# A change to a kernel

A Trainium2 kernel in raw Bass. Each change is traced through the code before it is run; then its result is given, and at the end why.

## The inputs

The reference program's inputs, by name, type and shape:

~~~text
L0_attn_hidden_states: float32 [8, 256, 256]
L0_attn_Wq: float32 [256, 256]
L0_attn_Wk: float32 [64, 256]
L0_attn_Wv: float32 [64, 256]
L0_attn_Wo: float32 [256, 256]
L0_ffn_gate_w: float32 [16, 256]
L0_ffn_expert_bias: float32 [16]
L0_ffn_w1: float32 [16, 256, 176]
L0_ffn_w2: float32 [16, 176, 256]
L0_ffn_w3: float32 [16, 256, 176]
L0_ffn_sw1: float32 [256, 352]
L0_ffn_sw2: float32 [352, 256]
L0_ffn_sw3: float32 [256, 352]
L0_c: float32 [8, 256]
L0_wmod: float32 [256, 1536]
~~~

## The kernel

This version passes the check below. Parts that the changes do not touch are left out, as marked.

~~~python
from contextlib import ExitStack
import numpy as np
import concourse.bass as bass
from concourse import mybir
ALU = mybir.AluOpType
ACT = mybir.ActivationFunctionType
AX = mybir.AxisListType
F32 = mybir.dt.float32
F32R = mybir.dt.float32r
BF16 = mybir.dt.bfloat16
U32 = mybir.dt.uint32
P = 128
B, S, HID = 8, 256, 256
QT = S // P
NT = B * QT
KC = HID // P
H, KV, D = 8, 2, 32
REP = H // KV
QKV = (H + 2 * KV) * D
NG = H + 2 * KV
WINDOW = 64
SOFTCAP = 30.0
Q_SCALE = 256.0
THETA = 1000000.0
SCORE_TO_TANH = Q_SCALE / float(np.sqrt(np.float32(D))) / SOFTCAP
MASKED_P = float(np.exp(np.float32(-SOFTCAP)))
LN_EPS, QK_EPS = 1e-5, 1e-6
E, INTER, TOPK, G, TOPK_G = 16, 176, 4, 4, 2
EG = E // G
SHARED = 2
NE = E + SHARED
HA = 112
HB = INTER - HA
HW = INTER + HB
GE = 3
SLOTS = 2 * GE
NG_E = NE // GE
UNITS = GE * NT
FAR = 1e30
K1, K0, SC = 128, 192, 320
PC = 384
# ... lines 42 to 58 left out
def build(nc, a, out):
    with ExitStack() as whole:
        def sb(name, shape, dt=F32, ctx=whole):
            return ctx.enter_context(nc.sbuf_tensor(name, shape, dt))
        mod_rows = nc.dram_tensor("mod_rows", [B, 4, HID], F32, kind="Internal").ap()
# ... lines 64 to 68 left out
        ident = sb("ident", [P, P])
        w = named({
# ... lines 71 to 81 left out
            "raw_in": whole.enter_context(nc.semaphore("w_raw_in")),
            "high_done": whole.enter_context(nc.semaphore("w_high_done")),
            "low_done": whole.enter_context(nc.semaphore("w_low_done")),
# ... lines 85 to 88 left out
def load_expert(sp, a, w, e):
    after(sp, w.low_done, 4 * e)
    for dst, src in ((w.w13_raw, "w13"), (w.w2a_raw, "w2a"), (w.w2b_raw, "w2b")):
        sp.dma_start(dst[:], a[src][bass.ds(e, 1)].rearrange("o p c -> p (o c)")).then_inc(w.raw_in, 16)
def split_expert(pool, w, e, slot):
# ... lines 94 to 100 left out
    pool.wait_ge(w.high_done, 3 * e + 3)
    pool.tensor_tensor(d13l, w.w13_raw[:], d13h.bitcast(F32), ALU.subtract).then_inc(w.low_done, 1)
    pool.tensor_tensor(d2l, w.w2a_raw[:], d2h.bitcast(F32), ALU.subtract).then_inc(w.low_done, 1)
    pool.tensor_tensor(d2b, w.w2b_raw[:], w.w2b_r[:].bitcast(F32), ALU.subtract).then_inc(w.low_done, 1)
    pool.wait_ge(w.low_done, 4 * e + 3)
    pool.tensor_tensor(w.tick[:, 1:2], w.tick_src[:], w.tick_src[:], ALU.mult)
    pool.tensor_copy(w.w2b[0:HB, bass.ds(slot, 1)].rearrange("p o n -> p (o n)"), w.w2b_raw[0:HB]).then_inc(w.low_done, 1)
def named(semaphores):
    return type("Semaphores", (), semaphores)
def after(eng, sem, count):
    if not (isinstance(count, int) and count <= 0):
        eng.wait_ge(sem, count)
def attention(nc, a, mod_rows, x1, h2h, h2l, gate_t, ident, w):
    with ExitStack() as ctx:
        def sb(name, shape, dt=F32):
            return ctx.enter_context(nc.sbuf_tensor(name, shape, dt))
        def sem(name):
            return ctx.enter_context(nc.semaphore(name))
        wqkv = sb("wqkv", [P, KC, QKV])
        wqkvh = sb("wqkvh", [P, KC, QKV], F32R)
        wqkvl = sb("wqkvl", [P, KC, QKV], F32R)
        wo = sb("wo", [P, KC, HID])
        woh = sb("woh", [P, KC, HID], F32R)
        wol = sb("wol", [P, KC, HID], F32R)
# ... lines 125 to 128 left out
        ct_silu = sb("ct_silu", [P, KC, B])
        mod_cols = sb("mod_cols", [P, 4, B])
        rows = sb("rows", [B, 4, HID])
        rows_neg = sb("rows_neg", [B, 2, HID])
        rows_sign = sb("rows_sign", [B, 2, HID])
        mask_f = sb("mask_f", [P, SC])
        mask = sb("mask", [P, SC], BF16)
        ident_b = sb("ident_b", [P, P], BF16)
# ... lines 137 to 162 left out
        probs = sb("probs", [P, 2, REP, PC])
        assert 2 * REP * PC == KC * 6 * HID
        wmod = probs[:].rearrange("p g r c -> p (g r c)").rearrange("p (c n) -> p c n", c=KC)
# ... lines 166 to 178 left out
        sc_ps = ctx.enter_context(nc.psum_tensor("sc_ps", [P, REP, 512], F32))
        tp = ctx.enter_context(nc.psum_tensor("tp", [P, KC, S], F32))
        qkv_ps = ctx.enter_context(nc.psum_tensor("qkv_ps", [P, QT, 512], F32))
        pv = ctx.enter_context(nc.psum_tensor("pv", [P, 512], F32))
# ... lines 183 to 203 left out
        def _(sp):
            sp.dma_start(ct[:], a["ct"]).then_inc(s.c_in, 16)
            sp.dma_start(wmod, a["wmod"]).then_inc(s.wmod_in, 16)
            def load_x(b):
                src = a["x"][2 * b:2 * b + 2].rearrange("b (t p) h -> p (b t) h", p=P)
                sp.dma_start(x1[:, 2 * b * QT:(2 * b + 2) * QT], src).then_inc(x_in[b], 16)
            def load_mod(b, p):
                if not (isinstance(b, int) and b < 2):
                    sp.wait_ge(s.h2_done, b - 1)
                src = mod_rows[bass.ds(b, 1), 0:3].rearrange("o r h -> o (r h)").to_broadcast([P, 3 * HID])
                sp.dma_start(mod[:, p].rearrange("p r h -> p (r h)"), src).then_inc(mod_in[p], 16)
            load_x(0)
            load_expert(sp, a, w, 0)
            sp.dma_start(ident[:], a["ident"]).then_inc(s.w_in, 16)
            sp.dma_start(wqkv[:], a["wqkv"]).then_inc(s.w_in, 16)
            sp.dma_start(rope[:], a["rope"]).then_inc(s.w_in, 16)
            sp.dma_start(mask_f[:], a["mask"]).then_inc(s.w_in, 16)
            sp.dma_start(wo[:], a["wo"]).then_inc(s.wo_in, 16)
            sp.dma_start(wgate[:], a["wgate"]).then_inc(s.wo_in, 16)
            for b in range(1, B // 2):
                load_x(b)
            sp.wait_ge(s.rows_done, 2)
            sp.dma_start(mod_rows.rearrange("b r h -> b (r h)"), rows[:].rearrange("b r h -> b (r h)")).then_inc(s.rows_stored, 16)
            sp.wait_ge(s.rows_stored, 16)
            load_mod(0, 0)
            load_mod(1, 1)
            with sp.Fori(1, B // 2) as i:
                for p in range(2):
                    load_expert(sp, a, w, i * 2 + p - 1)
                    load_mod(i * 2 + p, p)
        @block.gpsimd
        def _(pool):
            pool.memset(minus_half[:], -0.5).then_inc(s.pool_consts, 1)
            pool.memset(masked[:], MASKED_P).then_inc(s.pool_consts, 1)
            pool.memset(v[:, :, :, :, D:D + 1], 1.0).then_inc(s.pool_consts, 1)
            pool.memset(w.tick_src[:], 0.0).then_inc(s.pool_consts, 1)
            def first_rstd(b):
                pool.wait_ge(s.var_eps, b + 1)
                pool.tensor_tensor(rstd[:], veps[:], minus_half[:, 0:QT], ALU.pow).then_inc(s.rstd_done, 1)
            def rotate_sin(b):
                pool.wait_ge(s.qkv_done, b + 1)
                after(pool, s.rot_done, b)
                half = D // 2
                for t in range(QT):
                    src = qkv[:, t, 0:(H + KV) * D].rearrange("p (g d) -> p g d", d=D)
                    dst = rsin[:, t].rearrange("p (g d) -> p g d", d=D)
                    for lo, frm in ((0, half), (half, 0)):
                        tab = rope[:, 1, t, lo:lo + half].unsqueeze(1).to_broadcast([P, H + KV, half])
                        pool.tensor_tensor(dst[:, :, lo:lo + half], src[:, :, frm:frm + half], tab, ALU.mult).then_inc(s.rsin_done, 1)
            def group_rstd(b):
                pool.wait_ge(s.rn_eps, b + 1)
                pool.tensor_tensor(rn[:], meansq[:], minus_half[:], ALU.pow).then_inc(s.rn_done, 1)
            def normed_v(b, p):
                after(pool, s.pv_mm, 2 * b - 2)
                pool.wait_ge(s.rn_done, b + 1)
                for t in range(QT):
                    pool.tensor_tensor(
                        v[:, p, t, :, 0:D], qkv[:, t, (H + KV) * D:].rearrange("p (g d) -> p g d", d=D),
                        rn[:, t * NG + H + KV:(t + 1) * NG].unsqueeze(2).to_broadcast([P, KV, D]), ALU.mult).then_inc(s.v_done, 1)
            def step(b, p, lead=False, here=False, lag=False):
                if lead and isinstance(b, int) and b < 0:
                    pool.wait_ge(s.pool_consts, 4)
                    first_rstd(0)
                    pool.wait_ge(s.cols_mm, 1)
                    pool.wait_ge(s.rows_mm, 1)
                    pool.memset(probs[:, :, :, SC:PC], MASKED_P).then_inc(s.probs_set, 1)
                    pool.wait_ge(s.w_in, 64)
                if lead:
                    rotate_sin(b + 1)
                if lag:
                    pool.wait_ge(s.var2_eps, b)
                    pool.tensor_tensor(rstd2[:], veps2[:], minus_half[:, 0:QT], ALU.pow).then_inc(s.rstd2_done, 1)
                if lead:
                    group_rstd(b + 1)
                    normed_v(b + 1, 1 - p)
                    if not (isinstance(b, int) and b == B - 2):
                        first_rstd(b + 2)
                if lag:
                    pool.wait_ge(s.h2t_done, b)
                    pool.wait_ge(s.h2h_done, b)
                    high, low = (x[:, bass.ds(b - 1, 1)].rearrange("p o c q -> p (o c q)") for x in (h2h, h2l))
                    pool.tensor_tensor(low, h2t[:].rearrange("p c q -> p (c q)"), high.bitcast(F32), ALU.subtract).then_inc(s.h2l_done, 1)
                if here and not (isinstance(b, int) and b >= SLOTS):
                    split_expert(pool, w, b, b)
            batches(pool, step)
        @block.scalar
        def _(act):
            act.wait_ge(s.c_in, 16)
            act.activation(ct_tanh[:], ct[:], ACT.Tanh, scale=0.5).then_inc(s.ct_tanh_done, 1)
            act.wait_ge(s.rows_mm, 1)
            act.activation(rows[:].rearrange("b r h -> b (r h)")[:, 0:512], sc_ps[0:B, 0, :], ACT.Copy).then_inc(s.rows_copied, 1)
            act.activation(rows[:].rearrange("b r h -> b (r h)")[:, 512:1024], sc_ps[0:B, 1, :], ACT.Copy).then_inc(s.rows_copied, 1)
            act.wait_ge(s.w_in, 64)
            act.activation(wqkvh[:], wqkv[:], ACT.Copy).then_inc(s.wqkvh_done, 1)
            act.activation(mask[:], mask_f[:], ACT.Copy).then_inc(s.mask_set, 1)
            act.activation(ident_b[:], ident[:], ACT.Copy).then_inc(s.mask_set, 1)
            act.wait_ge(s.wo_in, 32)
            act.activation(woh[:], wo[:], ACT.Copy).then_inc(s.woh_done, 1)
            act.wait_ge(s.cols_done, 2)
            def modulated(b):
                act.wait_ge(s.xhat_t, b + 1)
                after(act, s.htl_done, b)
                after(act, s.qkv_mm, b)
                for c in range(KC):
                    scale, shift = (mod_cols[:, 2 * r + c, bass.ds(b, 1)] for r in (1, 0))
                    act.activation(ht[:, c], tp[:, c], ACT.Identity, scale=scale, bias=shift).then_inc(s.ht_done, 1)
                    act.activation(hth[:, c], tp[:, c], ACT.Identity, scale=scale, bias=shift).then_inc(s.hth_done, 1)
            def copy_qkv(b):
                act.wait_ge(s.qkv_mm, b + 1)
                after(act, s.q_done, b)
                after(act, s.k_done, b * QT * KV)
                after(act, s.v_done, b * QT)
                act.activation(qkv[:], qkv_ps[:, :, 0:QKV], ACT.Copy).then_inc(s.qkv_done, 1)
            def square(b):
                act.wait_ge(s.centered, b + 1)
                after(act, s.sumsq_done, b)
                act.activation(squares[:], qkv[:], ACT.Square).then_inc(s.squared, 1)
            def copy_qkt(b, p):
                after(act, s.scores_mm, 2 * b - 2)
                act.wait_ge(s.k_t, b + 1)
                act.activation(kt[:, p].rearrange("p g q -> p (g q)"), qkv_ps[:, 0, :], ACT.Copy).then_inc(s.kt_done, 1)
                act.wait_ge(s.q_t, b + 1)
                act.activation(qt[:, p], tp[:], ACT.Copy).then_inc(s.qt_done, 1)
            def cap(b, g):
                n = b * 2 + g
                act.wait_ge(s.scores_mm, n + 1)
                after(act, s.probs_done, n)
                act.activation(capped[:], sc_ps[:, :, 0:SC], ACT.Tanh, scale=SCORE_TO_TANH).then_inc(s.tanh_done, 1)
            def exps(b, g):
                n = b * 2 + g
                act.wait_ge(s.tanh_done, n + 1)
                act.wait_ge(s.pool_consts, 4)
                act.wait_ge(s.probs_set, 1)
                after(act, s.pv_mm, 2 * b)
                act.activation(probs[:, g, :, 0:SC], capped[:], ACT.Exp, scale=SOFTCAP).then_inc(s.probs_done, 1)
            def step(b, p, lead=False, here=False, lag=False):
                if lead:
                    modulated(b + 1)
                if here:
                    cap(b, 0)
                    exps(b, 0)
                if lead:
                    copy_qkv(b + 1)
                if lag:
                    act.wait_ge(s.attn_t, b)
                    after(act, s.wo_mm, b - 1)
                    act.activation(oth[:], tp[:], ACT.Copy).then_inc(s.oth_done, 1)
                if here:
                    cap(b, 1)
                if lead:
                    square(b + 1)
                if here:
                    exps(b, 1)
                if lag:
                    act.wait_ge(s.h2_t, b)
                    after(act, s.logits_mm, b - 1)
                    after(act, s.h2l_done, b - 1)
                    act.activation(h2t[:], tp[:], ACT.Copy).then_inc(s.h2t_done, 1)
                    act.activation(h2h[:, bass.ds(b - 1, 1)].rearrange("p o c q -> p (o c q)"), tp[:].rearrange("p c q -> p (c q)"),
                                   ACT.Copy).then_inc(s.h2h_done, 1)
                if lead:
                    copy_qkt(b + 1, 1 - p)
                if lag:
                    act.wait_ge(s.logits_mm, b)
                    act.activation(gate_t[:, bass.ds(b * 2 - 2, QT)], pv[:, 0:QT * E].rearrange("p (t e) -> p t e", e=E),
                                   ACT.Tanh, scale=0.5).then_inc(s.gate_done, 1)
            batches(act, step)
        @block.vector
        def _(dve):
            def gate_dve():
                dve.memset(tick[:], 0.0)
            dve.wait_ge(s.ct_tanh_done, 1)
            dve.tensor_scalar(ct_tanh[:], ct_tanh[:], 0.5, 0.5, ALU.mult, ALU.add).then_inc(s.consts_set, 1)
            dve.wait_ge(s.consts_set, 1)
            dve.tensor_tensor(ct_silu[:], ct_tanh[:], ct[:], ALU.mult).then_inc(s.ct_silu_done, 1)
            dve.wait_ge(s.cols_mm, 1)
            cols = pv[:, 0:4 * B].rearrange("p (m b) -> p m b", b=B)
            dve.tensor_copy(mod_cols[:, 0:2], cols[:, 0:2]).then_inc(s.cols_done, 1)
            dve.tensor_scalar(mod_cols[:, 2:4], cols[:, 2:4], 1.0, None, ALU.add).then_inc(s.cols_done, 1)
            dve.wait_ge(s.rows_copied, 2)
            dve.tensor_scalar(rows[:, 2], rows[:, 2], 1.0, None, ALU.add).then_inc(s.rows_done, 1)
            gates = rows[:, 0:4:3]
            dve.tensor_scalar(rows_neg[:], gates, -1.0, None, ALU.mult).then_inc(s.rows_neg_done, 1)
            dve.tensor_scalar(rows_sign[:], gates, 0.0, None, ALU.is_ge).then_inc(s.rows_sign_done, 1)
            dve.wait_ge(s.rows_neg_done, 1)
            dve.tensor_tensor(rows_neg[:], rows_neg[:], gates, ALU.max).then_inc(s.rows_neg_done, 1)
            dve.wait_ge(s.rows_sign_done, 1)
            dve.tensor_scalar(rows_sign[:], rows_sign[:], 2.0, -1.0, ALU.mult, ALU.add).then_inc(s.rows_sign_done, 1)
            dve.wait_ge(s.rows_neg_done, 2)
            dve.wait_ge(s.rows_sign_done, 2)
            dve.scalar_tensor_tensor(out=gates, in0=rows_neg[:], scalar=0.25, in1=rows_sign[:], op0=ALU.max, op1=ALU.mult).then_inc(s.rows_done, 1)
            dve.wait_ge(s.wqkvh_done, 1)
            dve.tensor_tensor(wqkvl[:], wqkv[:], wqkvh[:].bitcast(F32), ALU.subtract).then_inc(s.wqkvl_done, 1)
            dve.wait_ge(s.woh_done, 1)
            dve.tensor_tensor(wol[:], wo[:], woh[:].bitcast(F32), ALU.subtract).then_inc(s.wol_done, 1)
            def layernorm1_stats(b):
                if isinstance(b, int):
                    if b % 2 == 0:
                        dve.wait_ge(x_in[b // 2], 16)
                        gate_dve()
                else:
                    for n in range(1, B // 2):
                        dve.wait_ge(x_in[n], 16)
                    gate_dve()
                for t in range(QT):
                    dve.bn_stats(stats[:, t], x1[:, bass.ds(b * 2 + t, 1)]).then_inc(s.stats_done, 1)
                dve.wait_ge(s.stats_done, 2 * b + 2)
                gate_dve()
                for t in range(QT):
                    dve.bn_aggr(mv[:, t], stats[:, t]).then_inc(s.mv_done, 1)
                dve.wait_ge(s.mv_done, 2 * b + 2)
                dve.tensor_scalar(veps[:], mv[:, :, 1], LN_EPS, None, ALU.add).then_inc(s.var_eps, 1)
            def layernorm1_apply(b):
                after(dve, s.xhat_t, b)
                dve.wait_ge(s.rstd_done, b + 1)
                for t in range(QT):
                    dve.tensor_scalar(xhat[:, t], x1[:, bass.ds(b * 2 + t, 1)].rearrange("p o h -> p (o h)"), mv[:, t, 0:1], rstd[:, t:t + 1],
                                      ALU.subtract, ALU.mult).then_inc(s.xhat_done, 1)
            def rotate_cos(b):
                dve.wait_ge(s.qkv_done, b + 1)
                for t in range(QT):
                    tab = rope[:, 0, t].unsqueeze(1).to_broadcast([P, H + KV, D])
                    dve.tensor_tensor(rcos[:, t].rearrange("p (g d) -> p g d", d=D), qkv[:, t, 0:(H + KV) * D].rearrange("p (g d) -> p g d", d=D),
                                      tab, ALU.mult).then_inc(s.rcos_done, 1)
            groups = qkv[:].rearrange("p t (g d) -> p (t g) d", d=D)
            def centre(b):
                dve.wait_ge(s.rcos_done, (b + 1) * QT)
                dve.wait_ge(s.rsin_done, (b + 1) * 2 * QT)
                dve.tensor_tensor(qkv[:, :, 0:(H + KV) * D], rcos[:], rsin[:], ALU.add).then_inc(s.rot_done, 1)
                dve.wait_ge(s.rot_done, b + 1)
                dve.tensor_reduce(sums[:], groups, AX.X, ALU.add).then_inc(s.sums_done, 1)
                dve.wait_ge(s.sums_done, b + 1)
                dve.scalar_tensor_tensor(out=groups, in0=sums[:].unsqueeze(2).to_broadcast([P, QT * NG, D]), scalar=-1.0 / D, in1=groups,
                                         op0=ALU.mult, op1=ALU.add).then_inc(s.centered, 1)
            def mean_square(b):
                dve.wait_ge(s.squared, b + 1)
                dve.tensor_reduce(sumsq[:], squares[:].rearrange("p t (g d) -> p (t g) d", d=D), AX.X, ALU.add).then_inc(s.sumsq_done, 1)
                dve.wait_ge(s.sumsq_done, b + 1)
                dve.tensor_scalar(meansq[:], sumsq[:], 1.0 / D, QK_EPS, ALU.mult, ALU.add).then_inc(s.rn_eps, 1)
            def normed_q(b):
                dve.wait_ge(s.rn_done, b + 1)
                after(dve, s.q_t, b)
                dve.tensor_tensor(qn[:].rearrange("p t (g d) -> p t g d", d=D), qkv[:, :, 0:H * D].rearrange("p t (g d) -> p t g d", d=D),
                                  rn[:].rearrange("p (t g) -> p t g", g=NG)[:, :, 0:H].unsqueeze(3).to_broadcast([P, QT, H, D]),
                                  ALU.mult).then_inc(s.q_done, 1)
            def normed_k(b):
                after(dve, s.k_t, b)
                for t in range(QT):
                    for c in range(KV):
                        dve.tensor_scalar(kn[:, t, c], qkv[:, t, (H + c) * D:(H + c + 1) * D].unsqueeze(1).to_broadcast([P, REP, D]),
                                          rn[:, t * NG + H + c:t * NG + H + c + 1], None, ALU.mult).then_inc(s.k_done, 1)
            def normalise(b, g):
                n = b * 2 + g
# ... lines 457 to 463 left out
                dve.tensor_tensor(attn[:, :, g * REP * D:(g + 1) * REP * D].rearrange("p t (h d) -> p t h d", d=D), o[:, :, :, 0:D],
                                  rden[:].unsqueeze(3).to_broadcast([P, QT, REP, D]), ALU.mult).then_inc(s.attn_done, 1)
            def residual(b, p):
                dve.wait_ge(s.wo_mm, b + 1)
                dve.wait_ge(mod_in[p], 8 * (b - p) + 16)
                dve.tensor_tensor(gated[:], qkv_ps[:, 1].rearrange("p (t h) -> p t h", t=QT), mod[:, p, 0:1].to_broadcast([P, QT, HID]), ALU.mult)\
                    .then_inc(s.gated_done, 1)
                dve.wait_ge(s.gated_done, b + 1)
                x1_b = x1[:, bass.ds(b * 2, QT)]
                dve.tensor_tensor(x1_b, gated[:], x1_b, ALU.add).then_inc(s.x1_done, 1)
            def layernorm2(b):
                dve.wait_ge(s.x1_done, b + 1)
                gate_dve()
                for t in range(QT):
                    dve.bn_stats(stats2[:, t], x1[:, bass.ds(b * 2 + t, 1)]).then_inc(s.stats2_done, 1)
                dve.wait_ge(s.stats2_done, 2 * b + 2)
                gate_dve()
                for t in range(QT):
                    dve.bn_aggr(mv2[:, t], stats2[:, t]).then_inc(s.mv2_done, 1)
                dve.wait_ge(s.mv2_done, 2 * b + 2)
                dve.tensor_scalar(veps2[:], mv2[:, :, 1], LN_EPS, None, ALU.add).then_inc(s.var2_eps, 1)
            def normed2(b):
                after(dve, s.scaled2_done, b)
                dve.wait_ge(s.rstd2_done, b + 1)
                for t in range(QT):
                    dve.tensor_scalar(xhat2[:, t], x1[:, bass.ds(b * 2 + t, 1)].rearrange("p o h -> p (o h)"), mv2[:, t, 0:1], rstd2[:, t:t + 1],
                                      ALU.subtract, ALU.mult).then_inc(s.xhat2_done, 1)
            def modulate(b, p):
                dve.wait_ge(s.xhat2_done, (b + 1) * QT)
                dve.tensor_tensor(scaled2[:], xhat2[:], mod[:, p, 2:3].to_broadcast([P, QT, HID]), ALU.mult).then_inc(s.scaled2_done, 1)
                dve.wait_ge(s.scaled2_done, b + 1)
                after(dve, s.h2_t, b)
                dve.tensor_tensor(h2b[:], scaled2[:], mod[:, p, 1:2].to_broadcast([P, QT, HID]), ALU.add).then_inc(s.h2_done, 1)
            def step(b, p, lead=False, here=False, lag=False):
                if lead:
                    if isinstance(b, int) and b < 0:
                        layernorm1_stats(0)
                        layernorm1_apply(0)
                    dve.wait_ge(s.ht_done, (b + 2) * KC)
                    dve.wait_ge(s.hth_done, (b + 2) * KC)
                    after(dve, s.qkv_mm, b + 1)
                    dve.tensor_tensor(htl[:], ht[:], hth[:].bitcast(F32), ALU.subtract).then_inc(s.htl_done, 1)
                if lead:
                    rotate_cos(b + 1)
                if lag:
                    dve.wait_ge(s.oth_done, b)
                    after(dve, s.wo_mm, b - 1)
                    dve.tensor_tensor(otl[:], tp[:], oth[:].bitcast(F32), ALU.subtract).then_inc(s.otl_done, 1)
                if lead:
                    centre(b + 1)
                if lag:
                    residual(b - 1, 1 - p)
                    layernorm2(b - 1)
                if lead:
                    mean_square(b + 1)
                if lag:
                    normed2(b - 1)
                    modulate(b - 1, 1 - p)
                if here:
                    normalise(b, 0)
                if lead:
                    if not (isinstance(b, int) and b == B - 2):
                        layernorm1_stats(b + 2)
                    normed_q(b + 1)
                    normed_k(b + 1)
                    if not (isinstance(b, int) and b == B - 2):
                        layernorm1_apply(b + 2)
                if here:
                    normalise(b, 1)
            batches(dve, step)
        @block.tensor
        def _(pe):
            pe.wait_ge(s.ct_silu_done, 1)
            pe.wait_ge(s.wmod_in, 16)
            for m in range(4):
                for k in range(KC):
                    mm = pe.matmul(pv[:, m * B:(m + 1) * B], wmod[:, k, m * P:(m + 1) * P], ct_silu[:, k], start=(k == 0), stop=(k == KC - 1))
            mm.then_inc(s.cols_mm, 1)
            for m in range(2):
                for k in range(KC):
                    mm = pe.matmul(sc_ps[0:B, m], ct_silu[:, k], wmod[:, k, 512 + m * 512:1024 + m * 512], start=(k == 0), stop=(k == KC - 1))
            mm.then_inc(s.rows_mm, 1)
            def split3(out_ap, xh, xl, wh, wl):
                n = len(xh)
                for k in range(n):
                    pe.matmul(out_ap, xh[k], wh[k], start=(k == 0), stop=False)
                    pe.matmul(out_ap, xh[k], wl[k], start=False, stop=False)
                    mm = pe.matmul(out_ap, xl[k], wh[k], start=False, stop=(k == n - 1))
                return mm
            def turn_xhat(b):
                pe.wait_ge(s.xhat_done, (b + 1) * QT)
                if isinstance(b, int) and b == 0:
                    pe.wait_ge(s.w_in, 64)
                else:
                    pe.wait_ge(s.qt_done, b)
                for t in range(QT):
                    for c in range(KC):
                        mm = pe.transpose(tp[:, c, t * P:(t + 1) * P], xhat[:, t, c * P:(c + 1) * P], ident[:])
                mm.then_inc(s.xhat_t, 1)
            def project(b):
                pe.wait_ge(s.htl_done, b + 1)
                pe.wait_ge(s.hth_done, (b + 1) * KC)
                if isinstance(b, int) and b == 0:
                    pe.wait_ge(s.wqkvl_done, 1)
                else:
                    pe.wait_ge(s.kt_done, b)
                    after(pe, s.gated_done, b - 2)
                for t in range(QT):
                    mm = split3(qkv_ps[:, t, 0:QKV], [hth[:, c, t * P:(t + 1) * P] for c in range(KC)], [htl[:, c, t * P:(t + 1) * P] for c in range(KC)],
                                [wqkvh[:, c] for c in range(KC)], [wqkvl[:, c] for c in range(KC)])
                mm.then_inc(s.qkv_mm, 1)
            def turn_qk(b, lag):
                pe.wait_ge(s.k_done, (b + 1) * QT * KV)
                pe.wait_ge(s.qkv_done, b + 1)
                for t in range(QT):
                    for c in range(KV):
                        mm = pe.transpose(qkv_ps[:, 0, c * S + t * P:c * S + (t + 1) * P], kn[:, t, c].rearrange("p r d -> p (r d)"), ident[:])
                mm.then_inc(s.k_t, 1)
                pe.wait_ge(s.q_done, b + 1)
                pe.wait_ge(s.ht_done, (b + 1) * KC)
# ... lines 584 to 587 left out
                for t in range(QT):
                    for c in range(KV):
                        mm = pe.transpose(tp[:, c, t * P:(t + 1) * P], qn[:, t, c * P:(c + 1) * P], ident[:])
                mm.then_inc(s.q_t, 1)
            def scores(b, p, g):
                n = b * 2 + g
                if g == 0:
                    pe.wait_ge(s.qt_done, b + 1)
                    pe.wait_ge(s.kt_done, b + 1)
                if isinstance(b, int) and n == 0:
                    pe.wait_ge(s.rows_copied, 2)
                else:
                    pe.wait_ge(s.tanh_done, n)
                pe.wait_ge(s.mask_set, 2)
                for j in range(REP):
                    pe.matmul(sc_ps[:, j, 0:SC], ident_b[:], mask[:], start=True, stop=False, skip_group_check=True)
                for j in range(REP):
                    r = slice(j * D, (j + 1) * D)
                    pe.matmul(sc_ps[:, j, 0:K1], kt[r, p, g, P:S], qt[r, p, g, P:S], start=False, stop=False, skip_group_check=True, tile_position=(j * D, 0))
                for j in range(REP):
                    r = slice(j * D, (j + 1) * D)
                    mm = pe.matmul(sc_ps[:, j, K1:SC], kt[r, p, g, 0:P], qt[r, p, g, 0:K0], start=False, stop=True, skip_group_check=True, tile_position=(j * D, 0))
                mm.then_inc(s.scores_mm, 1)
            def weigh(b, p, g):
                n = b * 2 + g
                o = pv[:, 0:QT * REP * (D + 1)].rearrange("p (t h d) -> p t h d", t=QT, h=REP)
                pe.wait_ge(s.probs_done, n + 1)
                pe.wait_ge(s.pool_consts, 4)
                pe.wait_ge(s.probs_set, 1)
                if g == 0:
                    pe.wait_ge(s.v_done, (b + 1) * QT)
                    if isinstance(b, int) and b == 0:
                        pe.wait_ge(s.cols_done, 2)
                    after(pe, s.gate_done, b - 1)
                else:
                    pe.wait_ge(s.attn_done, n)
                pe.matmul(o[:, 0], masked[:], v[:, p, 1, g].unsqueeze(1).to_broadcast([P, REP, D + 1]), start=True, stop=False, skip_group_check=True)
                for j in range(REP):
                    pe.matmul(o[:, 0, j], probs[:, g, j, P:2 * P], v[:, p, 0, g], start=False, stop=True, skip_group_check=True)
                for j in range(REP):
                    pe.matmul(o[:, 1, j], probs[:, g, j, 2 * P:3 * P], v[:, p, 0, g], start=True, stop=False, skip_group_check=True)
                    mm = pe.matmul(o[:, 1, j], probs[:, g, j, 0:P], v[:, p, 1, g], start=False, stop=True, skip_group_check=True)
                mm.then_inc(s.pv_mm, 1)
            def step(b, p, lead=False, here=False, lag=False):
                if lead:
                    turn_xhat(b + 1)
                if here:
                    scores(b, p, 0)
                if lead:
                    project(b + 1)
                if lag:
                    pe.wait_ge(s.attn_done, 2 * b)
                    if lead:
                        pe.wait_ge(s.ht_done, (b + 2) * KC)
                        pe.wait_ge(s.hth_done, (b + 2) * KC)
                    else:
                        pe.wait_ge(s.qt_done, B)
                        pe.wait_ge(s.h2t_done, b - 1)
                        pe.wait_ge(s.h2h_done, b - 1)
                    for t in range(QT):
                        for c in range(KC):
                            mm = pe.transpose(tp[:, c, t * P:(t + 1) * P], attn[:, t, c * P:(c + 1) * P], ident[:])
                    mm.then_inc(s.attn_t, 1)
                if here:
                    scores(b, p, 1)
                if lag:
                    pe.wait_ge(s.otl_done, b)
                    pe.wait_ge(s.oth_done, b)
                    pe.wait_ge(s.wol_done, 1)
                    if lead:
                        pe.wait_ge(s.qkv_done, b + 2)
                    else:
                        after(pe, s.gated_done, b - 1)
                    for t in range(QT):
                        mm = split3(qkv_ps[:, 1, t * HID:(t + 1) * HID], [oth[:, c, t * P:(t + 1) * P] for c in range(KC)],
                                    [otl[:, c, t * P:(t + 1) * P] for c in range(KC)], [woh[:, c] for c in range(KC)], [wol[:, c] for c in range(KC)])
                    mm.then_inc(s.wo_mm, 1)
                if here:
                    weigh(b, p, 0)
                    weigh(b, p, 1)
                if lag:
                    pe.wait_ge(s.h2_done, b)
                    pe.wait_ge(s.otl_done, b)
                    for t in range(QT):
                        for c in range(KC):
                            mm = pe.transpose(tp[:, c, t * P:(t + 1) * P], h2b[:, t, c * P:(c + 1) * P], ident[:])
                    mm.then_inc(s.h2_t, 1)
                if lead:
                    turn_qk(b + 1, lag)
                if lag:
                    pe.wait_ge(s.h2t_done, b)
                    if here:
                        pe.wait_ge(s.attn_done, 2 * b + 2)
                    else:
                        pe.wait_ge(s.gate_done, b - 1)
                    for t in range(QT):
                        for c in range(KC):
                            mm = pe.matmul(pv[:, t * E:(t + 1) * E], h2t[:, c, t * P:(t + 1) * P], wgate[:, c], start=(c == 0), stop=(c == KC - 1))
                    mm.then_inc(s.logits_mm, 1)
            batches(pe, step)
def routing(nc, a, gate_t, cw):
    with ExitStack() as ctx:
        def sb(name, shape, dt=F32):
            return ctx.enter_context(nc.sbuf_tensor(name, shape, dt))
# ... lines 692 to 708 left out
        s = named({n: ctx.enter_context(nc.semaphore("r_" + n)) for n in
# ... lines 710 to 712 left out
        def _(sp):
            for n, (dst, src) in enumerate(((bias, "bias"), (lower, "lower"), (iota, "iota"))):
                d = dst[:] if n != 1 else dst[:].rearrange("p a b -> p (a b)")
                sp.dma_start(d, a[src]).then_inc(s.small_in, 16)
        @block.vector
        def _(dve):
            dve.wait_ge(s.small_in, 48)
            n_gate = [P, NT, G, G]
            dve.tensor_scalar(sig[:], gate_t[:], 0.5, 0.5, ALU.mult, ALU.add).then_inc(s.sig, 1)
            dve.wait_ge(s.sig, 1)
            dve.tensor_tensor(biased[:], sig[:], bias[:].unsqueeze(1).to_broadcast([P, NT, E]), ALU.add).then_inc(s.biased, 1)
            dve.wait_ge(s.biased, 1)
            dve.tensor_reduce(gmax[:], biased[:].rearrange("p t (g k) -> p t g k", g=G), AX.X, ALU.max).then_inc(s.gmax, 1)
            dve.wait_ge(s.gmax, 1)
            other, own = gmax[:].unsqueeze(2).to_broadcast(n_gate), gmax[:].unsqueeze(3).to_broadcast(n_gate)
            dve.tensor_tensor(g_gt[:], other, own, ALU.is_gt).then_inc(s.ggt, 1)
            dve.tensor_tensor(g_eq[:], other, own, ALU.is_equal).then_inc(s.geq, 1)
            dve.wait_ge(s.geq, 1)
            dve.tensor_tensor(g_eq[:], g_eq[:], lower[:].unsqueeze(1).to_broadcast(n_gate), ALU.mult).then_inc(s.geqm, 1)
            dve.wait_ge(s.geqm, 1)
            dve.wait_ge(s.ggt, 1)
            dve.tensor_tensor(g_gt[:], g_gt[:], g_eq[:], ALU.add).then_inc(s.ggt, 1)
            dve.wait_ge(s.ggt, 2)
            dve.tensor_reduce(rank[:], g_gt[:], AX.X, ALU.add).then_inc(s.rank, 1)
            dve.wait_ge(s.rank, 1)
            dve.tensor_scalar(gfar[:], rank[:], float(TOPK_G), -FAR, ALU.is_ge, ALU.mult).then_inc(s.gfar, 1)
            dve.tensor_scalar(rank[:], rank[:], float(TOPK_G), None, ALU.is_lt).then_inc(s.gfar, 1)
            dve.wait_ge(s.gfar, 2)
            spread = lambda g: g[:].unsqueeze(3).to_broadcast([P, NT, G, EG])
            b4 = biased[:].rearrange("p t (g k) -> p t g k", g=G)
            dve.tensor_tensor(b4, b4, spread(rank), ALU.mult).then_inc(s.maskg, 1)
            dve.wait_ge(s.maskg, 1)
            dve.tensor_tensor(b4, b4, spread(gfar), ALU.add).then_inc(s.masked, 1)
            dve.wait_ge(s.masked, 1)
            for t in range(NT):
                dve.max(top[:, t], biased[:, t]).then_inc(s.top, 1)
            for t in range(NT):
                dve.wait_ge(s.top, t + 1)
                dve.max_index(idx[:, t], top[:, t], biased[:, t]).then_inc(s.idx, 1)
            dve.wait_ge(s.idx, NT)
            dve.tensor_copy(idxf[:], idx[:, :, 0:TOPK]).then_inc(s.idxf, 1)
            dve.wait_ge(s.idxf, 1)
            for k in range(TOPK):
                dve.tensor_tensor(onehot[:, :, k], iota[:].unsqueeze(1).to_broadcast([P, NT, E]), idxf[:, :, k:k + 1].to_broadcast([P, NT, E]),
                                  ALU.is_equal).then_inc(s.onehot, 1)
            dve.wait_ge(s.onehot, TOPK)
            dve.tensor_reduce(picked[:], onehot[:].rearrange("p t k e -> p t e k"), AX.X, ALU.add).then_inc(s.picked, 1)
            dve.wait_ge(s.picked, 1)
            dve.tensor_tensor(wsel[:], picked[:], sig[:], ALU.mult).then_inc(s.wsel, 1)
            dve.wait_ge(s.wsel, 1)
            dve.tensor_reduce(wsum[:], wsel[:], AX.X, ALU.add).then_inc(s.wsum, 1)
            dve.wait_ge(s.wsum, 1)
            dve.reciprocal(wsum[:], wsum[:]).then_inc(s.wsum, 1)
            dve.wait_ge(s.wsum, 2)
            dve.tensor_tensor(cw[:, :, 0:E], wsel[:], wsum[:].unsqueeze(2).to_broadcast([P, NT, E]), ALU.mult).then_inc(s.cw, 1)
            dve.memset(cw[:, :, E:NE], 1.0).then_inc(s.cw, 1)
            dve.wait_ge(s.cw, 2)
def ffn(nc, a, out, mod_rows, x1, h2h, h2l, cw, w, ident):
    with ExitStack() as ctx:
        def sb(name, shape, dt=F32):
            return ctx.enter_context(nc.sbuf_tensor(name, shape, dt))
        def sem(name):
            return ctx.enter_context(nc.semaphore(name))
# ... lines 776 to 781 left out
        up = ctx.enter_context(nc.psum_tensor("up", [P, 4, 512], F32))
        ht_ps = ctx.enter_context(nc.psum_tensor("ht_ps", [P, 2, 512], F32))
        y_ps = ctx.enter_context(nc.psum_tensor("y_ps", [P, 2, 512], F32))
# ... lines 785 to 787 left out
        PAIR = 2 * UNITS
        def stream(eng, step, lag):
            for k in range(PAIR):
                step(0, k)
            with eng.Fori(1, NG_E // 2) as i:
                for k in range(PAIR):
                    step(i, k)
            for k in range(lag):
                step(NG_E // 2, k)
        def unit(i, k):
            return i * PAIR + k
        def there(i, k):
            return not isinstance(i, int) or 0 <= unit(i, k) < NG_E * UNITS
        def where(k):
            k %= PAIR
            return k % UNITS // GE, k // UNITS * GE + k % GE
        @block.sync
        def _(sp):
            for b in range(B):
                sp.dma_start(mod[:, b], mod_rows[b:b + 1, 3].to_broadcast([P, HID])).then_inc(s.mod_in, 16)
            with sp.Fori(SLOTS + 1, NE) as e:
                load_expert(sp, a, w, e)
            for b in range(B):
                sp.wait_ge(s.yo, b + 1)
                sp.dma_start(out[b * QT:(b + 1) * QT].rearrange("t p h -> p t h"), y[:, b * QT:(b + 1) * QT]).then_inc(s.stored, 16)
            sp.wait_ge(s.stored, 16 * B)
        @block.gpsimd
        def _(pool):
            with pool.Fori(1, NG_E // 2) as i:
                for j in range(SLOTS):
                    pool.wait_ge(s.down, i * (2 * UNITS) + (j // GE - 1) * UNITS)
                    pool.tensor_tensor(w.tick[:, 2:3], w.tick_src[:], w.tick_src[:], ALU.mult)
                    split_expert(pool, w, i * SLOTS + j, j)
            pool.wait_ge(s.mod_in, 16 * B)
            for b in range(B):
                y_b = y[:, b * QT:(b + 1) * QT]
                pool.wait_ge(s.summed, (NG_E - 1) * NT + (b + 1) * QT)
                pool.tensor_tensor(y_b, y_b, mod[:, b:b + 1].to_broadcast([P, QT, HID]), ALU.mult).then_inc(s.yg, 1)
                pool.wait_ge(s.yg, b + 1)
                pool.tensor_tensor(y_b, y_b, x1[:, b * QT:(b + 1) * QT], ALU.add).then_inc(s.yo, 1)
        @block.scalar
        def _(act):
            def gate(i, k):
                n = unit(i, k)
                act.wait_ge(s.up, n + 1)
                after(act, s.hid, n - 1)
                act.activation(silu[:, k % 2], up[:, k % 4, 0:INTER], ACT.Silu).then_inc(s.silu, 1)
            def high(i, k):
                n = unit(i, k)
                act.wait_ge(s.ht, n + 1)
                after(act, s.down, n - 1)
                act.activation(hth[:, k % 2].rearrange("p c q -> p (c q)"), ht_ps[:, k % 2, 0:2 * P], ACT.Copy).then_inc(s.hth, 1)
            def step(i, k):
                if there(i, k):
                    gate(i, k)
                if there(i, k - 2):
                    high(i, k - 2)
            stream(act, step, 2)
        @block.vector
        def _(dve):
            def hidden(i, k):
                n = unit(i, k)
                t, slot = where(k)
                weight = cw[:, t, bass.ds(i * SLOTS + slot, 1)]
                dve.wait_ge(s.silu, n + 1)
                after(dve, s.ht, n - 3)
                dve.scalar_tensor_tensor(out=hid[:, k % 4, 0:INTER], in0=silu[:, k % 2], scalar=weight,
                                         in1=up[:, k % 4, INTER:2 * INTER], op0=ALU.mult, op1=ALU.mult).then_inc(s.hid, 1)
                dve.wait_ge(s.hid, n + 1)
                dve.tensor_copy(hid[:, k % 4, INTER:HW], hid[:, k % 4, HA:INTER]).then_inc(s.dup, 1)
            def low(i, k):
                n = unit(i, k)
                dve.wait_ge(s.hth, n + 1)
                after(dve, s.down, n - 1)
                dve.tensor_tensor(htl[:, k % 2].rearrange("p c q -> p (c q)"), ht_ps[:, k % 2, 0:2 * P],
                                  hth[:, k % 2].rearrange("p c q -> p (c q)").bitcast(F32), ALU.subtract).then_inc(s.htl, 1)
            def collect(i, k):
                n = unit(i, k)
                t, slot = where(k)
                dve.wait_ge(s.down, n + 1)
                if isinstance(i, int) and n < UNITS:
                    dve.tensor_copy(y[:, t], y_ps[:, t % 2, 0:HID]).then_inc(s.summed, 1)
                else:
                    dve.tensor_tensor(y[:, t], y_ps[:, t % 2, 0:HID], y[:, t], ALU.add).then_inc(s.summed, 1)
            def step(i, k):
                if there(i, k):
                    hidden(i, k)
                if there(i, k - 2):
                    low(i, k - 2)
                if there(i, k - 4) and (k - 4) % GE == GE - 1:
                    collect(i, k - 4)
            stream(dve, step, 4)
        @block.tensor
        def _(pe):
            def up_mm(i, k):
                n = unit(i, k)
                t, slot = where(k)
                if t == 0:
                    pe.wait_ge(w.low_done, (i * SLOTS + slot) * 4 + 4)
                after(pe, s.hid, n - 3)
                o = up[:, k % 4, 0:2 * INTER]
                q = slice(t % QT * P, (t % QT + 1) * P)
                for c in range(KC):
                    xh, xl = h2h[:, t // QT, c, q], h2l[:, t // QT, c, q]
                    pe.matmul(o, xh, w.w13h[:, slot, c], start=(c == 0), stop=False)
                    pe.matmul(o, xh, w.w13l[:, slot, c], start=False, stop=False)
                    mm = pe.matmul(o, xl, w.w13h[:, slot, c], start=False, stop=(c == KC - 1))
                mm.then_inc(s.up, 1)
            def turn(i, k):
                n = unit(i, k)
                pe.wait_ge(s.dup, n + 1)
                after(pe, s.htl, n - 1)
                pe.transpose(ht_ps[:, k % 2, 0:P], hid[:, k % 4, 0:P], ident[:])
                pe.transpose(ht_ps[:, k % 2, P:2 * P], hid[:, k % 4, HA:HW], ident[:]).then_inc(s.ht, 1)
            def down_mm(i, k):
                n = unit(i, k)
                t, slot = where(k)
                q = k % 2
                pe.wait_ge(s.htl, n + 1)
                first, last = k % GE == 0, k % GE == GE - 1
                if first:
                    after(pe, s.summed, i * (PAIR // GE) + k // GE - 1)
                o = y_ps[:, t % 2, 0:HID]
                pe.matmul(o, hth[0:HA, q, 0], w.w2ah[:, slot], start=first, stop=False)
                pe.matmul(o, hth[0:HA, q, 0], w.w2al[:, slot], start=False, stop=False)
                pe.matmul(o, htl[0:HA, q, 0], w.w2ah[:, slot], start=False, stop=False)
                pe.matmul(o, hth[:, q, 1], w.w2b[:, slot], start=False, stop=False)
                pe.matmul(o, htl[:, q, 1], w.w2b[:, slot], start=False, stop=last).then_inc(s.down, 1)
            def step(i, k):
                if there(i, k):
                    up_mm(i, k)
                if there(i, k - 2):
                    turn(i, k - 2)
                if there(i, k - 3):
                    down_mm(i, k - 3)
            stream(pe, step, 3)
# ... lines 924 to 930 left out
    wqkv = np.concatenate([f["L0_attn_Wq"], f["L0_attn_Wk"], f["L0_attn_Wv"]]).T
# ... lines 932 to 944 left out
def kernel(**inputs):
# ... lines 946 to 949 left out
    for name, x in lay_out(inputs).items():
        x = np.ascontiguousarray(x)
        arrays[f"in_{name}"] = x
        args[name] = nc.dram_tensor(f"in_{name}", x.shape, mybir.dt.from_np(x.dtype), kind="ExternalInput").ap()
    out = nc.dram_tensor("out", (NT, P, HID), F32, kind="ExternalOutput").ap()
# ... lines 955 to 958 left out
~~~

## The check

Each version is built for the chip and then run in the instruction-level simulator with its race detector on. The run must end, and the outputs must be finite and agree with the reference within bounds. A version can fail by a data race, a semaphore race, a deadlock, NaN or inf, wrong values, a read of memory that it has not written, or a refusal by the build. The simulator fills memory that was never written with NaN and refuses most reads of bytes that still belong to an earlier tile.

## Change 1, to the kernel above

~~~diff
--- before.py
+++ after.py
@@ -264,9 +264,6 @@
                 if lead and isinstance(b, int) and b < 0:
                     pool.wait_ge(s.pool_consts, 4)
                     first_rstd(0)
-                    pool.wait_ge(s.cols_mm, 1)
-                    pool.wait_ge(s.rows_mm, 1)
-                    pool.memset(probs[:, :, :, SC:PC], MASKED_P).then_inc(s.probs_set, 1)
                     pool.wait_ge(s.w_in, 64)
                 if lead:
                     rotate_sin(b + 1)
@@ -278,6 +275,10 @@
                     normed_v(b + 1, 1 - p)
                     if not (isinstance(b, int) and b == B - 2):
                         first_rstd(b + 2)
+                if isinstance(b, int) and b < 0:
+                    pool.wait_ge(s.cols_mm, 1)
+                    pool.wait_ge(s.rows_mm, 1)
+                    pool.memset(probs[:, :, :, SC:PC], MASKED_P).then_inc(s.probs_set, 1)
                 if lag:
                     pool.wait_ge(s.h2t_done, b)
                     pool.wait_ge(s.h2h_done, b)
@@ -290,15 +291,8 @@
         def _(act):
             act.wait_ge(s.c_in, 16)
             act.activation(ct_tanh[:], ct[:], ACT.Tanh, scale=0.5).then_inc(s.ct_tanh_done, 1)
-            act.wait_ge(s.rows_mm, 1)
-            act.activation(rows[:].rearrange("b r h -> b (r h)")[:, 0:512], sc_ps[0:B, 0, :], ACT.Copy).then_inc(s.rows_copied, 1)
-            act.activation(rows[:].rearrange("b r h -> b (r h)")[:, 512:1024], sc_ps[0:B, 1, :], ACT.Copy).then_inc(s.rows_copied, 1)
             act.wait_ge(s.w_in, 64)
             act.activation(wqkvh[:], wqkv[:], ACT.Copy).then_inc(s.wqkvh_done, 1)
-            act.activation(mask[:], mask_f[:], ACT.Copy).then_inc(s.mask_set, 1)
-            act.activation(ident_b[:], ident[:], ACT.Copy).then_inc(s.mask_set, 1)
-            act.wait_ge(s.wo_in, 32)
-            act.activation(woh[:], wo[:], ACT.Copy).then_inc(s.woh_done, 1)
             act.wait_ge(s.cols_done, 2)
             def modulated(b):
                 act.wait_ge(s.xhat_t, b + 1)
@@ -339,6 +333,11 @@
             def step(b, p, lead=False, here=False, lag=False):
                 if lead:
                     modulated(b + 1)
+                if isinstance(b, int) and b < 0:
+                    act.activation(mask[:], mask_f[:], ACT.Copy).then_inc(s.mask_set, 1)
+                    act.activation(ident_b[:], ident[:], ACT.Copy).then_inc(s.mask_set, 1)
+                    act.wait_ge(s.wo_in, 32)
+                    act.activation(woh[:], wo[:], ACT.Copy).then_inc(s.woh_done, 1)
                 if here:
                     cap(b, 0)
                     exps(b, 0)
@@ -352,6 +351,10 @@
                     cap(b, 1)
                 if lead:
                     square(b + 1)
+                if isinstance(b, int) and b < 0:
+                    act.wait_ge(s.rows_mm, 1)
+                    act.activation(rows[:].rearrange("b r h -> b (r h)")[:, 0:512], sc_ps[0:B, 0, :], ACT.Copy).then_inc(s.rows_copied, 1)
+                    act.activation(rows[:].rearrange("b r h -> b (r h)")[:, 512:1024], sc_ps[0:B, 1, :], ACT.Copy).then_inc(s.rows_copied, 1)
                 if here:
                     exps(b, 1)
                 if lag:
@@ -376,26 +379,6 @@
             dve.tensor_scalar(ct_tanh[:], ct_tanh[:], 0.5, 0.5, ALU.mult, ALU.add).then_inc(s.consts_set, 1)
             dve.wait_ge(s.consts_set, 1)
             dve.tensor_tensor(ct_silu[:], ct_tanh[:], ct[:], ALU.mult).then_inc(s.ct_silu_done, 1)
-            dve.wait_ge(s.cols_mm, 1)
-            cols = pv[:, 0:4 * B].rearrange("p (m b) -> p m b", b=B)
-            dve.tensor_copy(mod_cols[:, 0:2], cols[:, 0:2]).then_inc(s.cols_done, 1)
-            dve.tensor_scalar(mod_cols[:, 2:4], cols[:, 2:4], 1.0, None, ALU.add).then_inc(s.cols_done, 1)
-            dve.wait_ge(s.rows_copied, 2)
-            dve.tensor_scalar(rows[:, 2], rows[:, 2], 1.0, None, ALU.add).then_inc(s.rows_done, 1)
-            gates = rows[:, 0:4:3]
-            dve.tensor_scalar(rows_neg[:], gates, -1.0, None, ALU.mult).then_inc(s.rows_neg_done, 1)
-            dve.tensor_scalar(rows_sign[:], gates, 0.0, None, ALU.is_ge).then_inc(s.rows_sign_done, 1)
-            dve.wait_ge(s.rows_neg_done, 1)
-            dve.tensor_tensor(rows_neg[:], rows_neg[:], gates, ALU.max).then_inc(s.rows_neg_done, 1)
-            dve.wait_ge(s.rows_sign_done, 1)
-            dve.tensor_scalar(rows_sign[:], rows_sign[:], 2.0, -1.0, ALU.mult, ALU.add).then_inc(s.rows_sign_done, 1)
-            dve.wait_ge(s.rows_neg_done, 2)
-            dve.wait_ge(s.rows_sign_done, 2)
-            dve.scalar_tensor_tensor(out=gates, in0=rows_neg[:], scalar=0.25, in1=rows_sign[:], op0=ALU.max, op1=ALU.mult).then_inc(s.rows_done, 1)
-            dve.wait_ge(s.wqkvh_done, 1)
-            dve.tensor_tensor(wqkvl[:], wqkv[:], wqkvh[:].bitcast(F32), ALU.subtract).then_inc(s.wqkvl_done, 1)
-            dve.wait_ge(s.woh_done, 1)
-            dve.tensor_tensor(wol[:], wo[:], woh[:].bitcast(F32), ALU.subtract).then_inc(s.wol_done, 1)
             def layernorm1_stats(b):
                 if isinstance(b, int):
                     if b % 2 == 0:
@@ -499,6 +482,12 @@
                     if isinstance(b, int) and b < 0:
                         layernorm1_stats(0)
                         layernorm1_apply(0)
+                    dve.wait_ge(s.cols_mm, 1)
+                    cols = pv[:, 0:4 * B].rearrange("p (m b) -> p m b", b=B)
+                    dve.tensor_copy(mod_cols[:, 0:2], cols[:, 0:2]).then_inc(s.cols_done, 1)
+                    dve.tensor_scalar(mod_cols[:, 2:4], cols[:, 2:4], 1.0, None, ALU.add).then_inc(s.cols_done, 1)
+                    dve.wait_ge(s.wqkvh_done, 1)
+                    dve.tensor_tensor(wqkvl[:], wqkv[:], wqkvh[:].bitcast(F32), ALU.subtract).then_inc(s.wqkvl_done, 1)
                     dve.wait_ge(s.ht_done, (b + 2) * KC)
                     dve.wait_ge(s.hth_done, (b + 2) * KC)
                     after(dve, s.qkv_mm, b + 1)
@@ -516,6 +505,21 @@
                     layernorm2(b - 1)
                 if lead:
                     mean_square(b + 1)
+                if isinstance(b, int) and b < 0:
+                    dve.wait_ge(s.rows_copied, 2)
+                    dve.tensor_scalar(rows[:, 2], rows[:, 2], 1.0, None, ALU.add).then_inc(s.rows_done, 1)
+                    gates = rows[:, 0:4:3]
+                    dve.tensor_scalar(rows_neg[:], gates, -1.0, None, ALU.mult).then_inc(s.rows_neg_done, 1)
+                    dve.tensor_scalar(rows_sign[:], gates, 0.0, None, ALU.is_ge).then_inc(s.rows_sign_done, 1)
+                    dve.wait_ge(s.rows_neg_done, 1)
+                    dve.tensor_tensor(rows_neg[:], rows_neg[:], gates, ALU.max).then_inc(s.rows_neg_done, 1)
+                    dve.wait_ge(s.rows_sign_done, 1)
+                    dve.tensor_scalar(rows_sign[:], rows_sign[:], 2.0, -1.0, ALU.mult, ALU.add).then_inc(s.rows_sign_done, 1)
+                    dve.wait_ge(s.rows_neg_done, 2)
+                    dve.wait_ge(s.rows_sign_done, 2)
+                    dve.scalar_tensor_tensor(out=gates, in0=rows_neg[:], scalar=0.25, in1=rows_sign[:], op0=ALU.max, op1=ALU.mult).then_inc(s.rows_done, 1)
+                    dve.wait_ge(s.woh_done, 1)
+                    dve.tensor_tensor(wol[:], wo[:], woh[:].bitcast(F32), ALU.subtract).then_inc(s.wol_done, 1)
                 if lag:
                     normed2(b - 1)
                     modulate(b - 1, 1 - p)
@@ -539,10 +543,6 @@
                 for k in range(KC):
                     mm = pe.matmul(pv[:, m * B:(m + 1) * B], wmod[:, k, m * P:(m + 1) * P], ct_silu[:, k], start=(k == 0), stop=(k == KC - 1))
             mm.then_inc(s.cols_mm, 1)
-            for m in range(2):
-                for k in range(KC):
-                    mm = pe.matmul(sc_ps[0:B, m], ct_silu[:, k], wmod[:, k, 512 + m * 512:1024 + m * 512], start=(k == 0), stop=(k == KC - 1))
-            mm.then_inc(s.rows_mm, 1)
             def split3(out_ap, xh, xl, wh, wl):
                 n = len(xh)
                 for k in range(n):
@@ -635,6 +635,11 @@
                     scores(b, p, 0)
                 if lead:
                     project(b + 1)
+                if isinstance(b, int) and b < 0:
+                    for m in range(2):
+                        for k in range(KC):
+                            mm = pe.matmul(sc_ps[0:B, m], ct_silu[:, k], wmod[:, k, 512 + m * 512:1024 + m * 512], start=(k == 0), stop=(k == KC - 1))
+                    mm.then_inc(s.rows_mm, 1)
                 if lag:
                     pe.wait_ge(s.attn_done, 2 * b)
                     if lead:
~~~

### Trace

1. The hunks, in order.
   - Pool: `memset(probs[..., SC:PC])` with its waits on `cols_mm` and `rows_mm` moves behind `first_rstd(b + 2)` under `b < 0`. It touches `probs`/`wmod` and `probs_set`.
   - Scalar prologue: the row copies (`sc_ps` banks 0 and 1 into `rows`), the `mask` and `ident_b` copies, and `woh` leave.
   - Scalar step: `mask`, `ident_b` and `woh` return after `modulated(b + 1)`, and the row copies return after `square(b + 1)`. Both are under `b < 0`.
   - Vector prologue: `mod_cols`, the `rows` arithmetic, `wqkvl` and `wol` leave.
   - Vector step, first insertion: `cols_mm` wait, two `mod_cols` writes from `pv`, `wqkvh_done` wait, `wqkvl` write.
   - Vector step, second insertion: `rows` arithmetic and `wol`, under `b < 0`.
   - Tensor: the rows matmuls move from the prologue to after `project(b + 1)`, under `b < 0`.

2. Does step(-1) deadlock? Pool runs `first_rstd(0)`, which needs `var_eps` 1, and Vector gives that in `layernorm1_stats(0)`. `layernorm1_apply(0)` then raises `xhat_done` to 2. Tensor has finished the column matmuls, so `cols_mm` is 1, and `turn_xhat(0)` gives `xhat_t` 1. Vector waits on `cols_mm` 1 and writes `mod_cols`, giving `cols_done` 2, which Scalar awaits before `modulated(0)`. Scalar raised `wqkvh_done` before that wait, so Vector also reaches `wqkvl_done` 1. `ht_done` 2 and `hth_done` 2 release `htl`, and `htl_done` 1 releases `project(0)`. No cycle up to here.

3. The rest of step(-1). Tensor issues the rows matmuls right after `project(0)` and raises `rows_mm`. Scalar goes `copy_qkv(0)` (`qkv_mm` 1), `square(0)` (`centered` 1), then the row copies, giving `rows_copied` 2. Vector runs `mean_square(0)` on `squared` 1 and only then waits `rows_copied` 2. Pool's `first_rstd(1)` needs `var_eps` 2 from `layernorm1_stats(1)`, which does not depend on `probs_set`. SP waits `rows_done` 2 only after its prologue loads. Nothing waits in a ring.

4. `wmod` is a view of `probs`. Is it overwritten before the moved matmuls read it? The Pool memset waits `rows_mm` 1, and `exps` waits `probs_set` 1. Those two lines close it. `sc_ps` is also safe: `scores` for n = 0 waits `rows_copied` 2, and for n = 1 onward `tanh_done` follows from it.

5. The moved Scalar copies: `mask` and `ident_b` read data covered by `act.wait_ge(s.w_in, 64)`, which still precedes them. Tensor waits `mask_set` 2. `woh` keeps `wo_in` 32 and `woh_done`, while `wol` keeps `woh_done` and `wol_done`. First readers are in the lag branch behind `oth_done`, which Scalar raises after `woh`.

6. Next, the first Vector insertion and its guard. The code now reads `if lead:`, then `if isinstance(b, int) and b < 0:` with only `layernorm1_stats(0)` and `layernorm1_apply(0)` beneath it. `dve.wait_ge(s.cols_mm, 1)` stands one level out, at the indentation of `dve.wait_ge(s.ht_done, (b + 2) * KC)`. The block therefore runs in every lead step: b = -1, and also 0, 1 and onward. `batches` is left out, but the leads must cover b + 1 from 0 to B - 1, as `B - 2` in the code shows. From the second trip `cols_mm` is already 1, so the wait holds nothing.

7. At b = 0, is `mod_cols` protected on its rewrite? Scalar's `modulated(1)` reads `mod_cols[:, 2 * r + c, 1]` after `xhat_t` 2, `htl_done` 1 and `qkv_mm` 1. `xhat_t` 2 comes from `turn_xhat(1)`, which needs `xhat_done` 4 and `qt_done` 1. `xhat_done` 4 is raised by `layernorm1_apply(1)` in Vector's step(-1), before the rewrite of step 0. Scalar's only wait on `cols_done` was `cols_done` 2 in its prologue, met by the first pair. The second pair raises it to 4, and nobody waits for that.

8. Could something else order them? Vector's wait on `ht_done` 4 and `hth_done` 4 stands after the rewrite, not before it. Between `xhat_done` 4 and the rewrite there may be `normalise(-1, 1)`, but that is not called with `here` false. So the write of `mod_cols[:, 0:2]` and `[:, 2:4]` by Vector and the read by Scalar's `modulated(1)` have no order in either direction. That is a data race on SBUF.

9. `pv` at b = 0: the Vector read is issued before `htl`, and `project(1)` waits `htl_done` 2 before `weigh(0, ...)` in Tensor's program. ScalarE and VectorE queues are strict FIFO per the Trainium skill's PSUM page, so this read has an ordering path, and no earlier write than the column matmuls exists.

10. `pv` at b = 2: in step 1 Tensor ends with the logits matmuls into `pv[:, t * E:(t + 1) * E]`, columns 0 to 31, after `attn_done` 4. Vector raises that value in `normalise(1, 1)`, then starts step 2 with the read of `pv` columns 0 to 31. It waits for `logits_mm` nowhere. This is an unordered matmul write against a Vector read of one bank; the PSUM page of the Trainium skill says such an overlap raises a collision error. The `gate_t` activation reads the same bank too.

11. Values: at b = 1 `pv` holds attention sums from `weigh(0, 1)`, so `mod_cols` receives those instead of shift and scale. Modulation of later batches would then be wrong. That follows the race of step 8.

12. The repeated `wqkvl` write: `project(0)` finished before `qkv_done` 1, which Vector awaited in `rotate_cos(0)`. `project(1)` waits `htl_done` 2, raised later on the same Vector queue. The bytes are identical. This repeat is harmless.

13. Semaphore side: extra increments of `cols_done` all come from Vector in order. Waits on it ask only for 2, reached by the first pair, so no ambiguous wait is found. Operand legality is unchanged, since the moved instructions are the same ones. `rows` and `wol` are guarded by `b < 0` and run once.

14. Ranking: the unguarded block first meets `modulated(1)` at b = 0 with an unordered write and read of `mod_cols`, present on every schedule. The `pv` bank race at b = 2 and the corrupted `mod_cols` values come later. With the race detector on, the forecast is a data race.

Verdict before the run: it fails with a data race (chance of passing: 3 in 100).

### Result

The version failed with a data race.

~~~text
RaceCondition: Single-core race (core 0)
READ(mod_cols) without proper synchronization with prior op WRITE(mod_cols) which is DVE instruction #43, but this READ is only synchronized with DVE instructions through #42.
Prior Instruction I-864 : DVE TensorCopy wait:S[cols_mm]>=1 out=[dt.float32@mod_cols_set:[[32, 128], [1, 16]]] in=[dt.float32@pv_set:[[512, 128], [1, 16]]]  update:S[cols_done]++1
Current Instruction I-436 : ACT Activation wait:S[qkv_mm]>=1 out=[dt.float32@ht_set:[[512, 128], [1, 256]]] in=[dt.float32@tp_set:[[512, 128], [1, 256]], dt.float32@mod_cols_set+1:[[32, 128], [1, 1]], dt.float32@mod_cols_set+17:[[32, 128], [1, 1]], 0] func=ActivationFunctionType.Identity  update:S[ht_done]++1
~~~

## Trying a fix

Steps 6 to 8 found this: I-864, the TensorCopy into `mod_cols` (DVE #43), recurs outside the `b < 0` guard. I-436, reading offsets +1 and +17 in `modulated(1)`, is ordered only through DVE #42. The six lines must run once.

~~~diff
--- before.py
+++ after.py
@@ -483,10 +483,10 @@
                         layernorm1_stats(0)
                         layernorm1_apply(0)
-                    dve.wait_ge(s.cols_mm, 1)
-                    cols = pv[:, 0:4 * B].rearrange("p (m b) -> p m b", b=B)
-                    dve.tensor_copy(mod_cols[:, 0:2], cols[:, 0:2]).then_inc(s.cols_done, 1)
-                    dve.tensor_scalar(mod_cols[:, 2:4], cols[:, 2:4], 1.0, None, ALU.add).then_inc(s.cols_done, 1)
-                    dve.wait_ge(s.wqkvh_done, 1)
-                    dve.tensor_tensor(wqkvl[:], wqkv[:], wqkvh[:].bitcast(F32), ALU.subtract).then_inc(s.wqkvl_done, 1)
+                        dve.wait_ge(s.cols_mm, 1)
+                        cols = pv[:, 0:4 * B].rearrange("p (m b) -> p m b", b=B)
+                        dve.tensor_copy(mod_cols[:, 0:2], cols[:, 0:2]).then_inc(s.cols_done, 1)
+                        dve.tensor_scalar(mod_cols[:, 2:4], cols[:, 2:4], 1.0, None, ALU.add).then_inc(s.cols_done, 1)
+                        dve.wait_ge(s.wqkvh_done, 1)
+                        dve.tensor_tensor(wqkvl[:], wqkv[:], wqkvh[:].bitcast(F32), ALU.subtract).then_inc(s.wqkvl_done, 1)
                     dve.wait_ge(s.ht_done, (b + 2) * KC)
                     dve.wait_ge(s.hth_done, (b + 2) * KC)
~~~

Indented under `b < 0`, the block writes `mod_cols` and `wqkvl` once, before `cols_done` 2 and `wqkvl_done` 1 release their readers. The later reads of `pv` vanish too. The counts match every printed wait, and the moved row work stays ordered by `rows_mm` and `rows_copied`. The remaining risk is an ordering that the old prologue supplied to a left-out line; the printed waits make that unlikely. Chance of passing: 91 in 100.

The patched version passed the check.

The run confirms that guarding the block removes the race and shows no other fault; the patched version was not run on a chip. The patch cures it and gives up no printed part of the change. "The six lines must run once" is too wide: by step 12 the repeated `wqkvl` write is harmless. "The later reads of `pv`" means the block's own: `gate_t`'s activation still reads it.

## Why change 1 failed

The deciding rule is the message's: a read must be synchronised with the prior write. A wait for at least a count holds only until that count is reached, so `act.wait_ge(s.cols_done, 2)` orders the first pair of writes and no later pair. Before the change the pair stood in Vector's prologue and ran once, ahead of that wait.

A chip would be harmed (not run). The step 0 repeat rewrites equal values, since `pv` still holds the column sums. From b = 1, by the code, the columns read from `pv` hold `weigh` results (from b = 2 possibly the logits of step 10), which become shift and scale.

The trace in hindsight. The forecast of a data race was right. Step 6 found the missing guard, and steps 7 and 8 named the pair in the message, with `xhat_done` 4 as the last Vector event that Scalar sees. Steps 6 and 8 lean on the left-out `batches` for which steps lead; the message settles that a repeat ran.

Steps 10 and 11 name further damage: the `pv` read beside the logits matmuls at b = 2, and attention sums in `mod_cols`. The run stopped before either. The patched version has neither, because the guarded block reads `pv` once, in step -1. It also drops the repeated `wqkvl` write, so its pass does not test step 12.

Step 5 is wrong about one reader. The first reader of `woh` is Vector's `wol` line in step -1, held by `woh_done`, and not the lag branch. The forecast does not rest on it.

To carry over. When prologue code moves into a step function, check which moved lines sit under the first-trip guard. For any line that repeats, check whether some wait, on whatever semaphore, still orders each repeat against the other engines' accesses to what it reads and writes, and whether its source buffer still holds the data it needs.
